# A change to a kernel

A Trainium2 kernel in raw Bass. Each change is traced through the code before it is run; then its result is given, and at the end why.

## The inputs

From the reference program:

~~~python
kernel_name = 'mk_adj_seq_d2_adj_128_4e14c1'
~~~

The reference program's inputs, by name, type and shape:

~~~text
x: float32 [8, 2048, 128]
adj: float32 [8, 2048, 2048]
L0_gnn_W1: float32 [128, 128]
L0_gnn_b1: float32 [128]
L0_gnn_W2: float32 [128, 128]
L0_gnn_b2: float32 [128]
L0_gnn_W3: float32 [128, 128]
L0_gnn_b3: float32 [128]
L1_gnn_W_w: float32 [128, 128]
L1_gnn_W_b: float32 [128]
L1_gnn_A: float32 [128, 128]
L1_gnn_gate_w: float32 [256, 1]
L1_gnn_gate_b: float32 [1]
~~~

## The kernel

This version passes the check below. Parts that the changes do not touch are left out, as marked.

~~~python
from contextlib import ExitStack
import concourse.bass as bass
from concourse import mybir
ALU = mybir.AluOpType
ACT = mybir.ActivationFunctionType
F32 = mybir.dt.float32
F32R = mybir.dt.float32r
BF16 = mybir.dt.bfloat16
AX_X = mybir.AxisListType.X
P = 128
N = 2048
Q = 4
C = 32
T = N // P
G = 4
TG = T // G
CH = N // G
L = 3
EPS = 1e-6
NEG = -9000000000000000.0
# ... lines 21 to 33 stand in the diff
        order += [(layer, t, h) for t in range(T - 2) for h in range(2)]
# ... lines 35 to 45 stand in the diff
    return max(u for u, (l, _, h) in enumerate(UNITS) if l == layer and h == g // 2)
def stage_count(v, slot):
    return sum(1 for w in range(v + 1) if w % NSTG == slot)
STAGES = [stage_count(NV - 1, s) for s in range(NSTG)]
def gnn_kernel(nc, x, adj, W1, b1, W2, b2, W3, b3, W_w, W_b, A, gate_w, gate_b, out):
    B = x.shape[0]
    nc.disable_value_cache = True
    with ExitStack() as ctx:
        def sem(name):
            return ctx.enter_context(nc.semaphore(name))
        base = (nc.sbuf_base + 63) // 64 * 64
        top = [base]
        def place(nbytes):
            at = top[0]
            top[0] += (nbytes + 31) // 32 * 32
            assert top[0] <= nc.sbuf_usable_end
            return at
        def sb(name, shape, dt, offset):
            return nc.alloc_sbuf_tensor_at(name, shape, dt, offset=offset)
        adj_t = sb("adj_t", [P, T, N], F32, place(T * N * 4))
        blk = [place(N * 4) for _ in range(4)]
        ring0 = place(RINGC * N * 4)
        feat = sb("feat", [P, T, P], F32, blk[0])
        deg_rows = sb("deg_rows", [P, 2, HALF], F32, blk[1])
        xs_hi = sb("xs_hi", [P, T, P], F32R, blk[2])
        xs_lo = sb("xs_lo", [P, T, P], F32R, blk[3])
        ut_lo = sb("ut_lo", [P, T, P], F32R, blk[0])
        ht_hi = sb("ht_hi", [P, N], F32R, blk[1])
# ... lines 74 to 85 stand in the diff
        mask = sb("mask", [P, HALF], BF16, pair0)
        h_in = [sb(f"h_in{s}", [P, P], F32, place(P * 4)) for s in range(2)]
        h_norm = [sb(f"h_norm{s}", [P, P], F32, place(P * 4)) for s in range(2)]
        w_sb = sb("w_sb", [P, L, P], F32, place(L * P * 4))
        ww_t = sb("ww_t", [P, P], F32, place(P * 4))
        sw_t = sb("sw_t", [P, P], F32, place(P * 4))
        ident = sb("ident", [P, P], F32, place(P * 4))
        bias = sb("bias", [P, L + 1, P], F32, place((L + 1) * P * 4))
        columns = sb("columns", [P, 15 + 8 * T], F32, place((15 + 8 * T) * 4))
        taken = [0]
        def cols(n):
# ... lines 97 to 99 left out
        gate = cols(2)
        gb = cols(1)
        deg_part = cols(2 * T).rearrange("p (t h) -> p t h", h=2)
        deg, root, newton, dinv = cols(T), cols(T), cols(T), cols(T)
        top_half, top_full, neg_top, total, inv_total = ([cols(1), cols(1)] for _ in range(5))
        coef_x, coef = cols(T), cols(T)
# ... lines 106 to 108 left out
        ps_z = [ctx.enter_context(nc.psum_tensor(f"ps_z{g}", [P, CH], F32)) for g in range(G)]
        ps_e = ctx.enter_context(nc.psum_tensor("ps_e", [P, N], F32))
        def bank(g):
            return ps_e[:, g * CH:(g + 1) * CH]
        x4_dram = nc.dram_tensor("x4_dram", (P, N), F32, kind="Internal").ap()
        h_dram = nc.dram_tensor("h_dram", (P, N), F32, kind="Internal").ap()
        s_const = sem("s_const")
        s_ident0, s_ident = sem("s_ident0"), sem("s_ident")
        s_wt, s_sym, s_wc, s_sw, s_swc = sem("s_wt"), sem("s_sym"), sem("s_wc"), sem("s_sw"), sem("s_swc")
        s_x = sem("s_x")
        s_rows = [sem(f"s_rows{s}") for s in range(2)]
        s_deg = sem("s_deg")
# ... lines 121 to 127 stand in the diff
        s_spill = [sem(f"s_spill{g}") for g in range(G)]
        s_xt, s_xtc = sem("s_xt"), sem("s_xtc")
# ... lines 130 to 140 stand in the diff
        s_rel, s_cg, s_coef0, s_coef, s_gt = (sem("s_rel"), sem("s_cg"), sem("s_coef0"),
                                              sem("s_coef"), sem("s_gt"))
        s_back = [sem(f"s_back{s}") for s in range(2)]
        s_diff, s_res = sem("s_diff"), sem("s_res")
        s_out = sem("s_out")
        s_met_dve, s_met_sp = sem("s_met_dve"), sem("s_met_sp")
        def natural(ap, g):
            return ap.rearrange("p (q g x) -> p g q x", q=Q, g=G)[:, g]
        def chunk_of_unit(buf, g):
            return buf[:, :, (g % 2) * P:(g % 2 + 1) * P]
        def half_columns(t, h):
            return adj_t[:, t].rearrange("p (q h x) -> p h q x", q=Q, h=2)[:, h]
        def by_tile(ap):
            return ap.rearrange("p (q s c) -> p q s c", q=Q, s=TG)
        def tile_major(ap):
            return ap.rearrange("p (s q c) -> p q s c", q=Q, s=TG)
        def by_quadrant(ap):
            return ap.rearrange("p (q x) -> p q x", q=Q)
        def tiles(buf, g):
            return buf[:, g * TG:(g + 1) * TG].rearrange("p s f -> p (s f)")
        def node_rows(dram, quadrant, t0, t1):
            per = N // Q
            return dram[quadrant * per + t0 * C:quadrant * per + t1 * C].rearrange("(t c) f -> c t f", c=C)
        bias_in = [b1, b2, b3, W_b]
        N_CONST = 5 + len(bias_in) + 4
        def settle(eng, passed):
            eng.sem_inc(passed, 1)
        def load_x(sp, b):
            for q in range(Q):
                sp.dma_start(feat[q * C:(q + 1) * C], node_rows(x[b], q, 0, T)).then_inc(s_x, 16)
        def load_rows(sp, b, k, first=False):
            for d in range(DEG_UNITS):
                if d >= 2 or not first:
                    sp.wait_ge(s_deg, DEG_UNITS * k + max(d - 1, 0))
                t, h = d // 2, d % 2
                for q in range(Q):
                    row = q * (N // Q) + t * C
                    sp.dma_start(deg_rows[q * C:(q + 1) * C, d % 2],
                                 adj[b, row:row + C, h * HALF:(h + 1) * HALF]).then_inc(s_rows[d % 2], 16)
        def load_stage(sp, b, k, v, first=False):
            if v >= NSTG or not first:
                sp.wait_ge(s_turned, NV * k + max(v - NSTG + 1, 0))
            J, r = v // (N // ROWS), v % (N // ROWS)
            for q in range(Q):
# ... lines 185 to 223 stand in the diff
            nc.scalar.activation(deg_rows[:, d % 2], deg_rows[:, d % 2], ACT.Copy,
                                 accum_out=deg_part[:, d // 2, d % 2:d % 2 + 1]).then_inc(s_deg, 1)
# ... lines 226 to 301 stand in the diff
                    act.wait_ge(s_pv, T * b + t - 1)
# ... lines 303 to 316 stand in the diff
            dve.wait_ge(s_stage[slot], 16 * Q * (STAGES[slot] * k + stage_count(v, slot)))
            dst = adj_t[:, J * TG:(J + 1) * TG, r * ROWS:(r + 1) * ROWS].rearrange("p t (n r) -> p t n r", r=C)
            src = stage[slot][:].rearrange("p n (t c) -> p t n c", t=TG)
            nc.vector.transpose(dst, src).then_inc(s_turned, 1)
        def degrees(dve, k):
            dve.wait_ge(s_deg, DEG_UNITS * (k + 1))
            nc.vector.scalar_tensor_tensor(out=deg[:], in0=deg_part[:, :, 0], scalar=EPS, in1=deg_part[:, :, 1],
                                           op0=ALU.add, op1=ALU.add).then_inc(s_dsum, 1)
        def inverse_root(dve, k):
            dve.wait_ge(s_root, k + 1)
            nc.vector.reciprocal(root[:], root[:]).then_inc(s_newton, 1)
            dve.wait_ge(s_newton, 4 * k + 1)
            nc.vector.tensor_tensor(newton[:], root[:], root[:], ALU.mult).then_inc(s_newton, 1)
            dve.wait_ge(s_newton, 4 * k + 2)
            nc.vector.tensor_tensor(newton[:], newton[:], deg[:], ALU.mult).then_inc(s_newton, 1)
            dve.wait_ge(s_newton, 4 * k + 3)
# ... lines 333 to 349 stand in the diff
            dve.wait_ge(s_zw, i + 1)
            for s in range(TG):
                t = g * TG + s
                yp = bank(g)[:, s * P:(s + 1) * P]
                last = nc.vector.scalar_tensor_tensor(out=yp, in0=yp, scalar=dinv[:, t:t + 1],
                                                      in1=bias[:, layer], op0=ALU.mult, op1=ALU.add)
            last.then_inc(s_affine, 1)
            dve.wait_ge(s_affine, i + 1)
            if layer < L - 1:
                nc.vector.scalar_tensor_tensor(out=tiles(feat, g), in0=bank(g), scalar=0.0, in1=tiles(feat, g),
# ... lines 360 to 378 stand in the diff
                    out=natural(ht_lo[:], g), in0=by_quadrant(bank(g)), scalar=wb_col[:, 0:1],
                    in1=natural(ht_hi[:], g).bitcast(F32),
                    op0=ALU.add, op1=ALU.subtract).then_inc(s_htlo, 1)
            for g in range(G):
                dve.wait_ge(s_uthi, G * b + g + 1)
                dve.wait_ge(s_spill[g], 16 * b + 16)
# ... lines 385 to 404 stand in the diff
                    dve.wait_ge(s_exp, T * b + t - 1)
                for h in range(2):
                    cols = slice(h * HALF, (h + 1) * HALF)
                    if h == 1 or t > 0:
                        dve.wait_ge(s_top, 2 * T * b + 2 * t + h)
                    nc.vector.tensor_scalar(mask[:], adj_t[:, t, cols], 0.0, NEG, ALU.is_le,
                                            ALU.mult).then_inc(s_mask, 1)
                    dve.wait_ge(s_mask, 2 * T * b + 2 * t + h + 1)
                    dve.wait_ge(s_e, 2 * T * b + 2 * t + h + 1)
                    settle(dve, s_met_dve)
                    nc.vector.tensor_tensor_reduce(
                        out=r[:, cols], in0=ps_e[:, cols], in1=mask[:], scale=1.0,
                        scalar=LOWEST if h == 0 else top_half[t % 2][:], op0=ALU.add, op1=ALU.max,
                        accum_out=(top_half if h == 0 else top_full)[t % 2][:]).then_inc(s_top, 1)
# ... lines 419 to 428 stand in the diff
                dve.wait_ge(s_exp, T * b + t + 1)
# ... lines 430 to 519 stand in the diff
                    banks = (2 * h, 2 * h + 1)
                    for g in banks:
                        nc.tensor.matmul(bank(g), ut_lo[:, t], ht_hi[:, g * CH:(g + 1) * CH], start=True, stop=False)
                    for g in banks:
                        nc.tensor.matmul(bank(g), ut_hi[:, t], ht_hi[:, g * CH:(g + 1) * CH], start=False, stop=False)
                    for g in banks:
                        last = nc.tensor.matmul(bank(g), ut_hi[:, t], ht_lo[:, g * CH:(g + 1) * CH],
                                                start=False, stop=True)
                    last.then_inc(s_e, 1)
# ... lines 529 to 571 stand in the diff
            sp.dma_start(raw_ww[:], W_w).then_inc(s_const, 16)
            sp.dma_start(raw_a[:], A).then_inc(s_const, 16)
            for i, w in enumerate((W1, W2, W3)):
                sp.dma_start(w_sb[:, i], w).then_inc(s_const, 16)
            for i, row in enumerate(bias_in):
                sp.dma_start(bias[:, i], row.partition_broadcast(P)).then_inc(s_const, 16)
            sp.dma_start(wb_col[:, 0:1], W_b.rearrange("(p o) -> p o", o=1)).then_inc(s_const, 16)
            for i in range(2):
                sp.dma_start(gate[:, i:i + 1], gate_w[i * P:(i + 1) * P]).then_inc(s_const, 16)
            sp.dma_start(gb[:], gate_b.partition_broadcast(P)).then_inc(s_const, 16)
            load_x(sp, 0)
            for v in range(NSTG):
                load_stage(sp, 0, 0, v, first=True)
# ... lines 585 to 604 stand in the diff
            nc.vector.tensor_copy(ww_t[:], bank(0)[:, 0:P]).then_inc(s_wc, 1)
            nc.vector.tensor_tensor(a_sym[:], bank(0)[:, P:2 * P], raw_a[:], ALU.add).then_inc(s_sym, 1)
            dve.wait_ge(s_sw, 1)
            nc.vector.tensor_copy(sw_t[:], bank(1)[:, 0:P]).then_inc(s_swc, 1)
            nc.vector.tensor_copy(wb_col[:, 1:2], bank(1)[:, P:P + 1]).then_inc(s_swc, 1)
            for v in range(NV):
# ... lines 611 to 617 stand in the diff
            pe.wait_ge(s_ident, 1)
            nc.tensor.transpose(bank(0)[:, 0:P], raw_ww[:], ident[:])
            nc.tensor.transpose(bank(0)[:, P:2 * P], raw_a[:], ident[:]).then_inc(s_wt, 1)
            pe.wait_ge(s_sym, 1)
            nc.tensor.matmul(bank(1)[:, 0:P], raw_ww[:], a_sym[:], start=True, stop=True)
# ... lines 623 to 629 stand in the diff
    import numpy as _np
    import concourse.bacc as _bacc
    from concourse import mybir as _mybir
    from concourse.bass_utils import run_bass_kernel_spmd as _run
# ... lines 634 to 644 left out
~~~

## The check

Each version is built for the chip and then run in the instruction-level simulator with its race detector on. The run must end, and the outputs must be finite and agree with the reference within bounds. A version can fail by a data race, a semaphore race, a deadlock, NaN or inf, wrong values, a read of memory that it has not written, or a refusal by the build. The simulator fills memory that was never written with NaN and refuses most reads of bytes that still belong to an earlier tile.

## Change 1, to the kernel above

~~~diff
--- before.py
+++ after.py
@@ -21,13 +21,14 @@
 LOWEST = -3.4e38
 NU = L * T * 2
 HALF = N // 2
-RINGU = 3
 ROWS = 256
 NB = ROWS // C
 NV = (N // ROWS) * G
+PER_J = N // ROWS
 NSTG = 3
 RINGC = 3
 DEG_UNITS = 2 * T
+SHARED = (0, T - 1)
 def unit_order():
     order = []
     for layer in range(L):
@@ -35,11 +36,19 @@
         order += [(layer, t, h) for h in range(2) for t in (T - 2, T - 1)]
     return order
 UNITS = unit_order()
-ON_POOL = [u % 4 == 1 for u in range(NU)]
+UL = NU // L
+ON_POOL = [u % 2 == 1 if u < UL else u % 12 in (1, 3, 6, 8, 11) for u in range(NU)]
+HI_ON_DVE = [ON_POOL[u] and u >= UL for u in range(NU)]
 POOL_PER_GRAPH = sum(ON_POOL)
 DVE_PER_GRAPH = NU - POOL_PER_GRAPH
-def lo_count(u, pool):
-    return sum(1 for v in range(u + 1) if ON_POOL[v] == pool)
+HI_DVE_PER_GRAPH = sum(HI_ON_DVE)
+HI_ACT_PER_GRAPH = NU - HI_DVE_PER_GRAPH
+RING3 = 20
+BUFFER = [(1, 2, 0)[u % 3] if u < RING3 else (1, 2, 0, 3)[u % 4] for u in range(NU)]
+def before(u):
+    return max((v for v in range(u) if BUFFER[v] == BUFFER[u]), default=None)
+def count(u, chosen):
+    return sum(1 for v in range(u + 1) if chosen[v])
 def last_unit(layer, t):
     return max(u for u, (l, s, _) in enumerate(UNITS) if l == layer and s == t)
 def chunk_done(layer, g):
@@ -74,12 +83,14 @@
         ht_lo = sb("ht_lo", [P, N], F32R, blk[2])
         ut_hi = sb("ut_hi", [P, T, P], F32R, blk[3])
         gathered = sb("gathered", [P, T, P], F32, blk[1])
-        a_hi = [sb(f"a_hi{s}", [P, Q, 2 * P], F32R, ring0 + s * N * 4) for s in range(RINGU)]
-        a_lo = [sb(f"a_lo{s}", [P, Q, 2 * P], F32R, ring0 + s * N * 4 + HALF * 4) for s in range(RINGU)]
         prob = [sb(f"prob{s}", [P, N], F32, ring0 + s * N * 4) for s in range(RINGC)]
         x4_t = sb("x4_t", [P, T, P], F32, ring0 + 1 * N * 4)
         h_rows = sb("h_rows", [P, T, P], F32, ring0 + 2 * N * 4)
-        stage = [sb(f"stage{s}", [P, NB, P], F32, place(NB * P * 4)) for s in range(NSTG)]
+        stage0 = place(NSTG * NB * P * 4)
+        stage = [sb(f"stage{s}", [P, NB, P], F32, stage0 + s * NB * P * 4) for s in range(NSTG)]
+        pieces = [ring0 + s * N * 4 for s in range(RINGC)] + [stage0]
+        a_hi = [sb(f"a_hi{s}", [P, Q, 2 * P], F32R, at) for s, at in enumerate(pieces)]
+        a_lo = [sb(f"a_lo{s}", [P, Q, 2 * P], F32R, at + HALF * 4) for s, at in enumerate(pieces)]
         pair0, pair1 = place(CH * 4), place(CH * 4)
         z_sb = [sb("z_sb0", [P, CH], F32, pair0), sb("z_sb1", [P, CH], F32, pair1)]
         x4_back = [sb("x4_back0", [P, CH], F32, pair0), sb("x4_back1", [P, CH], F32, pair1)]
@@ -121,7 +132,8 @@
         s_dsum, s_root, s_newton, s_dinv = sem("s_dsum"), sem("s_root"), sem("s_newton"), sem("s_dinv")
         s_stage = [sem(f"s_stage{s}") for s in range(NSTG)]
         s_turned = sem("s_turned")
-        s_hi, s_lo_dve, s_lo_pool = sem("s_hi"), sem("s_lo_dve"), sem("s_lo_pool")
+        s_hi_act, s_hi_dve = sem("s_hi_act"), sem("s_hi_dve")
+        s_lo_dve, s_lo_pool = sem("s_lo_dve"), sem("s_lo_pool")
         s_unit = sem("s_unit")
         s_zsb, s_zw, s_affine, s_h = sem("s_zsb"), sem("s_zw"), sem("s_affine"), sem("s_h")
         s_xhi, s_xlo = sem("s_xhi"), sem("s_xlo")
@@ -130,11 +142,11 @@
         s_ht, s_hthi, s_htlo = sem("s_ht"), sem("s_hthi"), sem("s_htlo")
         s_ut, s_uthi, s_utlo = sem("s_ut"), sem("s_uthi"), sem("s_utlo")
         s_hr, s_hrc = sem("s_hr"), sem("s_hrc")
-        s_hspill = sem("s_hspill")
+        s_hspill = [sem(f"s_hspill{g}") for g in range(G)]
         s_cx, s_cxc = sem("s_cx"), sem("s_cxc")
         s_e = sem("s_e")
         s_mask, s_top, s_neg = sem("s_mask"), sem("s_top"), sem("s_neg")
-        s_exp, s_prob = sem("s_exp"), sem("s_prob")
+        s_exp, s_prob, s_prob_dve = sem("s_exp"), sem("s_prob"), sem("s_prob_dve")
         s_inv, s_hnorm = sem("s_inv"), sem("s_hnorm")
         s_hin = [sem(f"s_hin{s}") for s in range(2)]
         s_pv = sem("s_pv")
@@ -185,39 +197,38 @@
                 col = q * (N // Q) + J * P
                 src = adj[b, r * ROWS:(r + 1) * ROWS, col:col + P].rearrange("(n c) j -> c n j", c=C)
                 sp.dma_start(stage[v % NSTG][q * C:(q + 1) * C], src).then_inc(s_stage[v % NSTG], 16)
-        def sync_graph(sp, b, more):
+        def sync_end(sp, b):
+            for g in range(G):
+                if g == 0:
+                    sp.wait_ge(s_top, 2 * T * b + 2 * T)
+                if g >= 2:
+                    sp.wait_ge(s_diff, G * b + g - 1)
+                sp.dma_start(x4_back[g % 2][:], x4_dram[:, g * CH:(g + 1) * CH]).then_inc(s_back[g % 2], 16)
+            for g in range(G):
+                sp.wait_ge(s_diff, G * b + g + 1)
+                for q in range(Q):
+                    sp.dma_start(node_rows(out[b], q, g * TG, (g + 1) * TG),
+                                 gathered[q * C:(q + 1) * C, g * TG:(g + 1) * TG]).then_inc(s_out, 16)
+            sp.wait_ge(s_out, 16 * G * Q * b + 16 * G * Q)
+        def sync_layers(sp, b, end, more):
+            if end:
+                sync_end(sp, b - 1)
             if more:
                 load_rows(sp, b + 1, b + 1)
-                for v in range(NSTG):
-                    load_stage(sp, b + 1, b + 1, v)
             for g in range(G):
                 sp.wait_ge(s_h, 12 * b + 2 * G + g + 1)
                 sp.dma_start(x4_dram[:, g * CH:(g + 1) * CH], tiles(feat, g)).then_inc(s_spill[g], 16)
-            sp.wait_ge(s_hrc, G * b + G)
-            sp.dma_start(h_dram, h_rows[:].rearrange("p t f -> p (t f)")).then_inc(s_hspill, 16)
-            sp.wait_ge(s_hspill, 16 * b + 16)
+            for g in range(G):
+                sp.wait_ge(s_hrc, G * b + g + 1)
+                sp.dma_start(h_dram[:, g * CH:(g + 1) * CH], tiles(h_rows, g)).then_inc(s_hspill[g], 16)
+        def sync_attention(sp, b, more):
             if more:
-                for v in range(NSTG, 8):
-                    load_stage(sp, b + 1, b + 1, v)
-                for v in range(8, 27):
+                for v in range(27):
                     load_stage(sp, b + 1, b + 1, v)
                 sp.wait_ge(s_e, 2 * T * b + 2 * T)
                 load_x(sp, b + 1)
                 for v in range(27, NV):
                     load_stage(sp, b + 1, b + 1, v)
-            for g in range(G):
-                sp.wait_ge(s_spill[g], 16 * b + 16)
-                if g == 0:
-                    sp.wait_ge(s_top, 2 * T * b + 2 * T)
-                if g >= 2:
-                    sp.wait_ge(s_diff, G * b + g - 1)
-                sp.dma_start(x4_back[g % 2][:], x4_dram[:, g * CH:(g + 1) * CH]).then_inc(s_back[g % 2], 16)
-            for g in range(G):
-                sp.wait_ge(s_res, G * b + g + 1)
-                for q in range(Q):
-                    sp.dma_start(node_rows(out[b], q, g * TG, (g + 1) * TG),
-                                 gathered[q * C:(q + 1) * C, g * TG:(g + 1) * TG]).then_inc(s_out, 16)
-            sp.wait_ge(s_out, 16 * G * Q * b + 16 * G * Q)
             settle(sp, s_met_sp)
         def sum_rows(act, k, d):
             act.wait_ge(s_rows[d % 2], 16 * Q * T * k + 16 * Q * (d // 2 + 1))
@@ -226,76 +237,104 @@
         def degree_root(act, k):
             act.wait_ge(s_dsum, k + 1)
             nc.scalar.activation(root[:], deg[:], ACT.Sqrt).then_inc(s_root, 1)
-        def split_x(act, b, layer, g):
-            if layer == 0:
+        def split_x(act, b, layer, t):
+            if layer == 0 and t == 0:
                 act.wait_ge(s_x, 16 * Q * b + 16 * Q)
                 act.wait_ge(s_dinv, b + 1)
-            else:
-                act.wait_ge(s_h, 12 * b + (layer - 1) * G + g + 1)
-                act.wait_ge(s_unit, NU * b + last_unit(layer - 1, g * TG + TG - 1) + 1)
-            for t in range(g * TG, (g + 1) * TG):
-                last = nc.scalar.activation(xs_hi[:, t], feat[:, t], ACT.Copy, scale=dinv[:, t:t + 1])
-            last.then_inc(s_xhi, 1)
-        def make_hi(act, b, u):
+            elif layer > 0:
+                act.wait_ge(s_h, 12 * b + (layer - 1) * G + t // TG + 1)
+                act.wait_ge(s_unit, NU * b + last_unit(layer - 1, t) + 1)
+            nc.scalar.activation(xs_hi[:, t], feat[:, t], ACT.Copy, scale=dinv[:, t:t + 1]).then_inc(s_xhi, 1)
+        def wait_buffer(eng, b, end, u):
+            layer, t, _ = UNITS[u]
+            if before(u) is not None:
+                eng.wait_ge(s_unit, NU * b + before(u) + 1)
+            elif BUFFER[u] < RINGC and end:
+                eng.wait_ge(s_pv, T * b - RINGC + 1 + u)
+            if layer == 0:
+                eng.wait_ge(s_turned, NV * b + (NV if BUFFER[u] == RINGC else PER_J * (t // TG) + PER_J))
+        def make_hi(act, b, end, u):
             layer, t, h = UNITS[u]
-            if u >= RINGU:
-                act.wait_ge(s_unit, NU * b + u - RINGU + 1)
-            if layer == 0:
-                act.wait_ge(s_turned, NV * b + 8 * (t // TG) + 8)
-            nc.scalar.activation(a_hi[u % RINGU][:], half_columns(t, h), ACT.Copy).then_inc(s_hi, 1)
-        def move_z(act, b, layer, g):
+            wait_buffer(act, b, end, u)
+            nc.scalar.activation(a_hi[BUFFER[u]][:], half_columns(t, h), ACT.Copy).then_inc(s_hi_act, 1)
+        def move_z(act, b, end, layer, g):
             i = layer * G + g
             act.wait_ge(s_unit, NU * b + chunk_done(layer, g) + 1)
+            if i == 0 and end:
+                act.wait_ge(s_diff, G * b)
             if i >= 2:
                 act.wait_ge(s_zw, 12 * b + i - 1)
             nc.scalar.activation(tile_major(z_sb[g % 2][:]), by_tile(ps_z[g][:]), ACT.Copy).then_inc(s_zsb, 1)
-        def scalar_graph(act, b, more):
-            for g in range(G):
-                split_x(act, b, 0, g)
+        def scalar_end(act, b):
+            act.wait_ge(s_pv, T * b + T)
+            for g in range(G):
+                nc.scalar.activation(tile_major(tiles(gathered, g)), by_tile(ps_z[g][:]), ACT.Relu).then_inc(s_rel, 1)
+        def scalar_layers(act, b, end, more):
+            split_x(act, b, 0, 0)
+            if end:
+                scalar_end(act, b - 1)
+            for t in range(1, TG):
+                split_x(act, b, 0, t)
             summed = 0
             for u in range(NU):
-                make_hi(act, b, u)
-                layer, t, h = UNITS[u]
-                if more and u % 3 == 2:
+                layer, since = UNITS[u][0], u % UL
+                if layer == 0 and since in (4, 8, 12):
+                    for t in range(since, since + TG):
+                        split_x(act, b, 0, t)
+                if layer > 0:
+                    if since == 1:
+                        move_z(act, b, end, layer - 1, 0)
+                        move_z(act, b, end, layer - 1, 1)
+                    if since == 3:
+                        split_x(act, b, layer, 0)
+                        move_z(act, b, end, layer - 1, 2)
+                        move_z(act, b, end, layer - 1, 3)
+                        for t in range(1, TG):
+                            split_x(act, b, layer, t)
+                    if since in (6, 10, 14):
+                        for t in range(since - 2, since - 2 + TG):
+                            split_x(act, b, layer, t)
+                if not HI_ON_DVE[u]:
+                    make_hi(act, b, end, u)
+                if more and u > UL - 6 and u % 2 == 0 and summed < DEG_UNITS:
                     sum_rows(act, b + 1, summed)
                     summed += 1
-                for g in range(G):
-                    if chunk_done(layer, g) + 1 == u:
-                        pass
-                if u == chunk_done(layer, 0) + 2 or u == chunk_done(layer, 2):
-                    first = 0 if u == chunk_done(layer, 0) + 2 else 2
-                    if first == 2:
-                        for g in range(2):
-                            pass
-                if u % (NU // L) == NU // L - 1:
-                    for g in range(G):
-                        move_z(act, b, layer, g)
-                    if layer < L - 1:
-                        for g in range(G):
-                            split_x(act, b, layer + 1, g)
-            for g in range(G):
+            for g in range(G):
+                move_z(act, b, end, L - 1, g)
+            while more and summed < DEG_UNITS:
+                sum_rows(act, b + 1, summed)
+                summed += 1
+            def transposed(g):
                 act.wait_ge(s_xt, G * b + g + 1)
                 nc.scalar.activation(tiles(x4_t, g), ps_z[g][:], ACT.Copy).then_inc(s_xtc, 1)
-            for g in range(G):
+            def h_transposed(g):
                 act.wait_ge(s_ht, G * b + g + 1)
-                if g == 0 and more:
-                    act.wait_ge(s_deg, DEG_UNITS * (b + 2))
-                elif g == 0:
+                if g == 0 and not more:
                     act.wait_ge(s_out, 16 * G * Q * b)
                 nc.scalar.activation(natural(ht_hi[:], g), by_quadrant(bank(g)), ACT.Identity,
                                      bias=wb_col[:, 0:1]).then_inc(s_hthi, 1)
+            transposed(0)
+            for g in range(G):
+                if g + 1 < G:
+                    transposed(g + 1)
+                h_transposed(g)
             for g in range(G):
                 act.wait_ge(s_ut, G * b + g + 1)
                 nc.scalar.activation(tiles(ut_hi, g), ps_z[g][:], ACT.Identity,
                                      bias=wb_col[:, 1:2]).then_inc(s_uthi, 1)
+        def scalar_attention(act, b, more):
+            def load_h(t):
+                act.wait_ge(s_hspill[t // TG], 16 * b + 16)
+                if t >= 2:
+                    act.wait_ge(s_hnorm, T * b + t - 1)
+                act.dma_start(h_in[t % 2][:], h_dram[:, t * P:(t + 1) * P]).then_inc(s_hin[t % 2], 16)
             for t in range(T):
                 act.wait_ge(s_neg, T * b + t + 1)
                 nc.scalar.activation(prob[t % RINGC][:], prob[t % RINGC][:], ACT.Exp, bias=neg_top[t % 2][:],
                                      accum_out=total[t % 2][:]).then_inc(s_exp, 1)
                 if t == 0:
-                    act.wait_ge(s_hspill, 16 * b + 16)
-                    for s in range(2):
-                        act.dma_start(h_in[s][:], h_dram[:, s * P:(s + 1) * P]).then_inc(s_hin[s], 16)
+                    load_h(0)
+                    load_h(1)
                 act.wait_ge(s_hin[t % 2], 16 * (T // 2) * b + 16 * (t // 2 + 1))
                 act.wait_ge(s_inv, T * b + t + 1)
                 if t >= 2:
@@ -303,14 +342,9 @@
                 nc.scalar.activation(h_norm[t % 2][:], h_in[t % 2][:], ACT.Copy,
                                      scale=inv_total[t % 2][:]).then_inc(s_hnorm, 1)
                 if t + 2 < T:
-                    act.wait_ge(s_hnorm, T * b + t + 1)
-                    act.dma_start(h_in[t % 2][:], h_dram[:, (t + 2) * P:(t + 3) * P]).then_inc(s_hin[t % 2], 16)
+                    load_h(t + 2)
                 if more and t == 8:
                     degree_root(act, b + 1)
-            act.wait_ge(s_pv, T * b + T)
-            for g in range(G):
-                nc.scalar.activation(tile_major(tiles(gathered, g)), by_tile(ps_z[g][:]), ACT.Relu).then_inc(s_rel, 1)
-            act.wait_ge(s_diff, G * b + G)
         def turn(dve, k, v):
             J, r = v // (N // ROWS), v % (N // ROWS)
             slot = v % NSTG
@@ -333,17 +367,22 @@
             nc.vector.tensor_scalar(newton[:], newton[:], -0.5, 1.5, ALU.mult, ALU.add).then_inc(s_newton, 1)
             dve.wait_ge(s_newton, 4 * k + 4)
             nc.vector.tensor_tensor(dinv[:], newton[:], root[:], ALU.mult).then_inc(s_dinv, 1)
-        def split_x_lo(dve, b, layer, g):
-            dve.wait_ge(s_xhi, 12 * b + layer * G + g + 1)
-            for t in range(g * TG, (g + 1) * TG):
-                last = nc.vector.scalar_tensor_tensor(out=xs_lo[:, t], in0=feat[:, t], scalar=dinv[:, t:t + 1],
-                                                      in1=xs_hi[:, t].bitcast(F32), op0=ALU.mult,
-                                                      op1=ALU.subtract)
-            last.then_inc(s_xlo, 1)
+        def split_x_lo(dve, b, layer, t):
+            dve.wait_ge(s_xhi, L * T * b + layer * T + t + 1)
+            nc.vector.scalar_tensor_tensor(out=xs_lo[:, t], in0=feat[:, t], scalar=dinv[:, t:t + 1],
+                                           in1=xs_hi[:, t].bitcast(F32), op0=ALU.mult,
+                                           op1=ALU.subtract).then_inc(s_xlo, 1)
+        def make_hi_dve(dve, b, end, u):
+            _, t, h = UNITS[u]
+            wait_buffer(dve, b, end, u)
+            nc.vector.tensor_copy(a_hi[BUFFER[u]][:], half_columns(t, h)).then_inc(s_hi_dve, 1)
         def make_lo(eng, ops, b, u, signal):
-            layer, t, h = UNITS[u]
-            eng.wait_ge(s_hi, NU * b + u + 1)
-            ops.tensor_tensor(a_lo[u % RINGU][:], half_columns(t, h), a_hi[u % RINGU][:].bitcast(F32),
+            _, t, h = UNITS[u]
+            if HI_ON_DVE[u]:
+                eng.wait_ge(s_hi_dve, HI_DVE_PER_GRAPH * b + count(u, HI_ON_DVE))
+            else:
+                eng.wait_ge(s_hi_act, HI_ACT_PER_GRAPH * b + u + 1 - count(u, HI_ON_DVE))
+            ops.tensor_tensor(a_lo[BUFFER[u]][:], half_columns(t, h), a_hi[BUFFER[u]][:].bitcast(F32),
                               ALU.subtract).then_inc(signal, 1)
         def epilogue(dve, b, layer, g):
             i = 12 * b + layer * G + g
@@ -360,19 +399,61 @@
                                                op0=ALU.max, op1=ALU.add).then_inc(s_h, 1)
             else:
                 nc.vector.tensor_tensor(tiles(feat, g), bank(g), tiles(feat, g), ALU.add).then_inc(s_h, 1)
-        def vector_graph(dve, b, more):
-            for g in range(G):
-                split_x_lo(dve, b, 0, g)
+        def end_gate(dve, b):
+            dve.wait_ge(s_cg, b + 1)
+            nc.vector.scalar_tensor_tensor(out=coef[:], in0=bank(3)[:, 0:T], scalar=gb[:], in1=coef_x[:],
+                                           op0=ALU.add, op1=ALU.add).then_inc(s_coef, 1)
+        def end_chunk(dve, b, g):
+            if g == 0:
+                dve.wait_ge(s_coef, b + 1)
+            dve.wait_ge(s_gt, G * b + g + 1)
+            dve.wait_ge(s_back[g % 2], 32 * b + 16 * (g // 2 + 1))
+            back = x4_back[g % 2]
+            nc.vector.tensor_tensor(back[:], back[:], bank(g), ALU.subtract).then_inc(s_coef0, 1)
+            dve.wait_ge(s_coef0, G * b + g + 1)
+            for s in range(TG):
+                t = g * TG + s
+                last = nc.vector.scalar_tensor_tensor(out=gathered[:, t], in0=back[:, s * P:(s + 1) * P],
+                                                      scalar=coef[:, t:t + 1], in1=bank(g)[:, s * P:(s + 1) * P],
+                                                      op0=ALU.mult, op1=ALU.add)
+            last.then_inc(s_diff, 1)
+        def vector_end(dve, b):
+            end_gate(dve, b)
+            for g in range(G):
+                end_chunk(dve, b, g)
+        def vector_layers(dve, b, end, more):
             for u in range(NU):
+                layer, since = UNITS[u][0], u % UL
+                if layer == 0:
+                    if since in (0, 4, 8, 12):
+                        for t in range(since, since + TG):
+                            split_x_lo(dve, b, 0, t)
+                    if end and since % 2 == 1 and since < 2 * PER_J:
+                        if since == 1:
+                            dve.wait_ge(s_prob, T * b)
+                        turn(dve, b, NV - PER_J + since // 2)
+                    if end and since == 17:
+                        end_gate(dve, b - 1)
+                    if end and since in (21, 23, 25, 27):
+                        end_chunk(dve, b - 1, (since - 21) // 2)
+                else:
+                    if since == 0:
+                        epilogue(dve, b, layer - 1, 0)
+                        epilogue(dve, b, layer - 1, 1)
+                        for t in range(TG):
+                            split_x_lo(dve, b, layer, t)
+                    if since in (3, 6):
+                        epilogue(dve, b, layer - 1, since // 3 + 1)
+                    if since in (5, 8, 11):
+                        g = (since - 2) // 3
+                        for t in range(g * TG, (g + 1) * TG):
+                            split_x_lo(dve, b, layer, t)
+                if u + 1 < NU and HI_ON_DVE[u + 1]:
+                    make_hi_dve(dve, b, end, u + 1)
                 if not ON_POOL[u]:
                     make_lo(dve, nc.vector, b, u, s_lo_dve)
-                layer = UNITS[u][0]
-                if u % (NU // L) == NU // L - 1:
-                    for g in range(G):
-                        epilogue(dve, b, layer, g)
-                    if layer < L - 1:
-                        for g in range(G):
-                            split_x_lo(dve, b, layer + 1, g)
+            for g in range(G):
+                epilogue(dve, b, L - 1, g)
             for g in range(G):
                 dve.wait_ge(s_hthi, G * b + g + 1)
                 nc.vector.scalar_tensor_tensor(
@@ -385,20 +466,18 @@
                 nc.vector.scalar_tensor_tensor(out=tiles(ut_lo, g), in0=ps_z[g][:], scalar=wb_col[:, 1:2],
                                                in1=tiles(ut_hi, g).bitcast(F32), op0=ALU.add,
                                                op1=ALU.subtract).then_inc(s_utlo, 1)
-            for g in range(G):
+        def vector_attention(dve, b, more):
+            def rows_of_h(g):
                 dve.wait_ge(s_hr, G * b + g + 1)
                 for s in range(TG):
-                    last = nc.vector.tensor_tensor(h_rows[:, g * TG + s], bank(g)[:, s * P:(s + 1) * P],
+                    last = nc.vector.tensor_tensor(h_rows[:, g * TG + s], ps_z[g][:, s * P:(s + 1) * P],
                                                    bias[:, L], ALU.add)
                 last.then_inc(s_hrc, 1)
-            dve.wait_ge(s_cx, b + 1)
-            nc.vector.tensor_copy(coef_x[:], ps_z[0][:, 0:T]).then_inc(s_cxc, 1)
-            if more:
-                degrees(dve, b + 1)
             for t in range(T):
                 r = prob[t % RINGC]
-                if t == 1:
-                    dve.wait_ge(s_hspill, 16 * b + 16)
+                if t == 2:
+                    for g in range(G):
+                        dve.wait_ge(s_hspill[g], 16 * b + 16)
                 if t >= RINGC:
                     dve.wait_ge(s_pv, T * b + t - RINGC + 1)
                 if t >= 2:
@@ -419,10 +498,17 @@
                 dve.wait_ge(s_top, 2 * T * b + 2 * t + 2)
                 nc.vector.tensor_scalar(neg_top[t % 2][:], top_full[t % 2][:], -1.0, None,
                                         ALU.mult).then_inc(s_neg, 1)
+                if t == 0:
+                    for g in range(G):
+                        rows_of_h(g)
+                    dve.wait_ge(s_cx, b + 1)
+                    nc.vector.tensor_copy(coef_x[:], ps_z[0][:, 0:T]).then_inc(s_cxc, 1)
+                    if more:
+                        degrees(dve, b + 1)
                 if more and t >= TG:
                     for v in (2 * (t - TG), 2 * (t - TG) + 1):
-                        if v % 8 == 0:
-                            dve.wait_ge(s_prob, T * b + TG * (v // 8) + TG)
+                        if v % PER_J == 0:
+                            dve.wait_ge(s_prob, T * b + TG * (v // PER_J) + TG)
                         turn(dve, b + 1, v)
                 if more and t == 9:
                     inverse_root(dve, b + 1)
@@ -430,90 +516,101 @@
                 if t >= 2:
                     dve.wait_ge(s_hnorm, T * b + t - 1)
                 nc.vector.reciprocal(inv_total[t % 2][:], total[t % 2][:]).then_inc(s_inv, 1)
-            if more:
-                dve.wait_ge(s_prob, T * b + T)
-                for v in range(24, NV):
-                    turn(dve, b + 1, v)
-            dve.wait_ge(s_cg, b + 1)
-            nc.vector.scalar_tensor_tensor(out=coef[:], in0=bank(3)[:, 0:T], scalar=gb[:], in1=coef_x[:],
-                                           op0=ALU.add, op1=ALU.add).then_inc(s_coef, 1)
-            dve.wait_ge(s_coef, b + 1)
-            for g in range(G):
-                dve.wait_ge(s_gt, G * b + g + 1)
-                dve.wait_ge(s_back[g % 2], 32 * b + 16 * (g // 2 + 1))
-                back = x4_back[g % 2]
-                nc.vector.tensor_tensor(back[:], back[:], bank(g), ALU.subtract).then_inc(s_coef0, 1)
-                dve.wait_ge(s_coef0, G * b + g + 1)
-                for s in range(TG):
-                    t = g * TG + s
-                    last = nc.vector.scalar_tensor_tensor(out=gathered[:, t], in0=back[:, s * P:(s + 1) * P],
-                                                          scalar=coef[:, t:t + 1],
-                                                          in1=bank(g)[:, s * P:(s + 1) * P],
-                                                          op0=ALU.mult, op1=ALU.add)
-                last.then_inc(s_diff, 1)
-                dve.wait_ge(s_diff, G * b + g + 1)
-                dve.sem_inc(s_res, 1)
-        def gather_unit(pe, b, u):
+                if t in SHARED:
+                    nc.vector.tensor_tensor(r[:, HALF:], r[:, HALF:], adj_t[:, t, HALF:],
+                                            ALU.mult).then_inc(s_prob_dve, 1)
+        def gather_unit(pe, b, end, u):
             layer, t, h = UNITS[u]
-            if t == 0 and h == 0:
-                pe.wait_ge(s_xlo, 12 * b + layer * G + 1)
-            elif t % TG == 0 and h == 0:
-                pe.wait_ge(s_xlo, 12 * b + layer * G + t // TG + 1)
+            if h == 0:
+                pe.wait_ge(s_xlo, L * T * b + layer * T + t + 1)
             if t == 0 and layer > 0:
                 pe.wait_ge(s_zsb, 12 * b + (layer - 1) * G + 2 * h + 2)
-            signal = s_lo_pool if ON_POOL[u] else s_lo_dve
-            per = POOL_PER_GRAPH if ON_POOL[u] else DVE_PER_GRAPH
-            pe.wait_ge(signal, per * b + lo_count(u, ON_POOL[u]))
-            hi, lo = a_hi[u % RINGU], a_lo[u % RINGU]
-            g0 = 2 * h
-            for g in (g0, g0 + 1):
+            elif t == 0 and end:
+                pe.wait_ge(s_rel, G * b - 2 + 2 * h)
+            if ON_POOL[u]:
+                pe.wait_ge(s_lo_pool, POOL_PER_GRAPH * b + count(u, ON_POOL))
+            else:
+                pe.wait_ge(s_lo_dve, DVE_PER_GRAPH * b + u + 1 - count(u, ON_POOL))
+            hi, lo = a_hi[BUFFER[u]], a_lo[BUFFER[u]]
+            pair = (2 * h, 2 * h + 1)
+            for g in pair:
                 nc.tensor.matmul(ps_z[g][:], xs_lo[:, t], chunk_of_unit(hi, g), start=t == 0, stop=False)
-            for g in (g0, g0 + 1):
+            for g in pair:
                 nc.tensor.matmul(ps_z[g][:], xs_hi[:, t], chunk_of_unit(hi, g), start=False, stop=False)
-            for g in (g0, g0 + 1):
+            for g in pair:
                 last = nc.tensor.matmul(ps_z[g][:], xs_hi[:, t], chunk_of_unit(lo, g), start=False,
                                         stop=t == T - 1)
             last.then_inc(s_unit, 1)
-        def weight_z(pe, b, layer, g):
+        def weight_z(pe, b, end, layer, g):
             pe.wait_ge(s_zsb, 12 * b + layer * G + g + 1)
             if layer > 0:
                 pe.wait_ge(s_h, 12 * b + (layer - 1) * G + g + 1)
+            elif end and g == 0:
+                pe.wait_ge(s_diff, G * b)
             for s in range(TG):
                 last = nc.tensor.matmul(bank(g)[:, s * P:(s + 1) * P], z_sb[g % 2][:, s * P:(s + 1) * P],
                                         w_sb[:, layer], start=True, stop=True)
             last.then_inc(s_zw, 1)
-        def tensor_graph(pe, b, more):
+        def tensor_gate(pe, b):
+            pe.wait_ge(s_rel, G * b + G)
+            pe.wait_ge(s_top, 2 * T * b + 2 * T)
+            for t in range(T):
+                last = nc.tensor.matmul(bank(3)[:, t:t + 1], gathered[:, t], gate[:, 1:2], start=True, stop=True)
+            last.then_inc(s_cg, 1)
+        def tensor_rows(pe, b):
+            for g in range(G):
+                if g == 3:
+                    pe.wait_ge(s_coef, b + 1)
+                for s in range(TG):
+                    last = nc.tensor.transpose(bank(g)[:, s * P:(s + 1) * P], gathered[:, g * TG + s], ident[:])
+                last.then_inc(s_gt, 1)
+        def tensor_end(pe, b):
+            tensor_gate(pe, b)
+            tensor_rows(pe, b)
+        def tensor_layers(pe, b, end, more):
             for u in range(NU):
-                gather_unit(pe, b, u)
-                layer = UNITS[u][0]
-                if u % (NU // L) == NU // L - 1:
-                    for g in range(G):
-                        weight_z(pe, b, layer, g)
-            for g in range(G):
+                layer, since = UNITS[u][0], u % UL
+                if since == UL - 1:
+                    weight_z(pe, b, end, layer, 0)
+                    weight_z(pe, b, end, layer, 1)
+                gather_unit(pe, b, end, u)
+                if since == UL - 1:
+                    weight_z(pe, b, end, layer, 2)
+                    weight_z(pe, b, end, layer, 3)
+                if end and u == 14:
+                    tensor_gate(pe, b - 1)
+                if end and u == 18:
+                    tensor_rows(pe, b - 1)
+            def transpose_x(g):
                 pe.wait_ge(s_h, 12 * b + 2 * G + g + 1)
                 for s in range(TG):
                     last = nc.tensor.transpose(ps_z[g][:, s * P:(s + 1) * P], feat[:, g * TG + s], ident[:])
                 last.then_inc(s_xt, 1)
-            for g in range(G):
+            transpose_x(0)
+            for g in range(G):
+                if g + 1 < G:
+                    transpose_x(g + 1)
                 pe.wait_ge(s_xtc, G * b + g + 1)
                 nc.tensor.matmul(bank(g), ww_t[:], tile_major(tiles(x4_t, g)), start=True, stop=True).then_inc(s_ht, 1)
             for g in range(G):
                 nc.tensor.matmul(ps_z[g][:], sw_t[:], tiles(x4_t, g), start=True, stop=True).then_inc(s_ut, 1)
-            for g in range(G):
-                pe.wait_ge(s_htlo, G * b + g + 1)
-                for s in range(TG):
-                    last = nc.tensor.matmul(bank(g)[:, s * P:(s + 1) * P], x4_t[:, g * TG + s], ww_t[:],
-                                            start=True, stop=True)
-                last.then_inc(s_hr, 1)
-            pe.wait_ge(s_utlo, G * b + 1)
-            for t in range(T):
-                last = nc.tensor.matmul(ps_z[0][:, t:t + 1], x4_t[:, t], gate[:, 0:1], start=True, stop=True)
-            last.then_inc(s_cx, 1)
+        def tensor_attention(pe, b, more):
+            def rows_of_h():
+                for g in range(G):
+                    pe.wait_ge(s_utlo, G * b + g + 1)
+                    for s in range(TG):
+                        last = nc.tensor.matmul(ps_z[g][:, s * P:(s + 1) * P], x4_t[:, g * TG + s], ww_t[:],
+                                                start=True, stop=True)
+                    last.then_inc(s_hr, 1)
+                pe.wait_ge(s_hrc, G * b + 1)
+                for t in range(T):
+                    last = nc.tensor.matmul(ps_z[0][:, t:t + 1], x4_t[:, t], gate[:, 0:1], start=True, stop=True)
+                last.then_inc(s_cx, 1)
             def scores(t):
                 if t % TG == 0:
                     pe.wait_ge(s_utlo, G * b + t // TG + 1)
                 if t == 0:
-                    pe.wait_ge(s_hrc, G * b + G)
+                    pe.wait_ge(s_htlo, G * b + G)
                 for h in range(2):
                     if t > 0:
                         pe.wait_ge(s_top, 2 * T * b + 2 * t - 1 + h)
@@ -529,43 +626,41 @@
             def gather(t):
                 if t == 0:
                     pe.wait_ge(s_cxc, b + 1)
-                    pe.wait_ge(s_utlo, G * b + G)
                 pe.wait_ge(s_prob, T * b + t + 1)
+                if t in SHARED:
+                    pe.wait_ge(s_prob_dve, len(SHARED) * b + SHARED.index(t) + 1)
                 pe.wait_ge(s_hnorm, T * b + t + 1)
                 for g in range(G):
                     last = nc.tensor.matmul(ps_z[g][:], h_norm[t % 2][:], natural(prob[t % RINGC][:], g),
                                             start=t == 0, stop=t == T - 1)
                 last.then_inc(s_pv, 1)
             scores(0)
+            rows_of_h()
             scores(1)
             for t in range(T):
                 if t + 2 < T:
                     scores(t + 2)
                 gather(t)
-            pe.wait_ge(s_rel, G * b + G)
-            pe.wait_ge(s_top, 2 * T * b + 2 * T)
-            for t in range(T):
-                last = nc.tensor.matmul(bank(3)[:, t:t + 1], gathered[:, t], gate[:, 1:2], start=True, stop=True)
-            last.then_inc(s_cg, 1)
-            for g in range(G):
-                if g == 3:
-                    pe.wait_ge(s_coef, b + 1)
-                for s in range(TG):
-                    last = nc.tensor.transpose(bank(g)[:, s * P:(s + 1) * P], gathered[:, g * TG + s], ident[:])
-                last.then_inc(s_gt, 1)
-            pe.wait_ge(s_diff, G * b + G)
-        def pool_graph(pool, b, more):
+        def pool_layers(pool, b, end, more):
             for u in range(NU):
                 if ON_POOL[u]:
                     make_lo(pool, nc.gpsimd, b, u, s_lo_pool)
+        def pool_attention(pool, b, more):
             for t in range(T):
                 pool.wait_ge(s_exp, T * b + t + 1)
-                r = prob[t % RINGC]
-                nc.gpsimd.tensor_tensor(r[:], r[:], adj_t[:, t], ALU.mult).then_inc(s_prob, 1)
-        def graphs(eng, body):
-            with eng.Fori(0, B - 1) as b:
-                body(eng, b, True)
-            body(eng, B - 1, False)
+                cols = slice(0, HALF if t in SHARED else N)
+                r = prob[t % RINGC][:, cols]
+                nc.gpsimd.tensor_tensor(r, r, adj_t[:, t, cols], ALU.mult).then_inc(s_prob, 1)
+        def graphs(eng, layers, attention, end):
+            layers(eng, 0, False, True)
+            with eng.Fori(0, B - 2) as b:
+                attention(eng, b, True)
+                layers(eng, b + 1, True, True)
+            attention(eng, B - 2, True)
+            layers(eng, B - 1, True, False)
+            attention(eng, B - 1, False)
+            if end is not None:
+                end(eng, B - 1)
         block = ctx.enter_context(nc.Block())
         @block.sync
         def _(sp):
@@ -585,20 +680,20 @@
             load_rows(sp, 0, 0, first=True)
             for v in range(NSTG, NV):
                 load_stage(sp, 0, 0, v, first=True)
-            graphs(sp, sync_graph)
+            graphs(sp, sync_layers, sync_attention, sync_end)
         @block.scalar
         def _(act):
             for d in range(DEG_UNITS):
                 sum_rows(act, 0, d)
             degree_root(act, 0)
-            graphs(act, scalar_graph)
+            graphs(act, scalar_layers, scalar_attention, scalar_end)
         @block.gpsimd
         def _(pool):
             nc.gpsimd.memset(ident[:], 0.0).then_inc(s_ident0, 1)
             pool.wait_ge(s_ident0, 1)
             nc.gpsimd.affine_select(out=ident[:], in_=ident[:], compare_op=ALU.not_equal, fill=1.0, base=0,
                                     pattern=[[-1, P]], channel_multiplier=1).then_inc(s_ident, 1)
-            graphs(pool, pool_graph)
+            graphs(pool, pool_layers, pool_attention, None)
         @block.vector
         def _(dve):
             dve.wait_ge(s_wt, 1)
@@ -611,7 +706,7 @@
                 turn(dve, 0, v)
             degrees(dve, 0)
             inverse_root(dve, 0)
-            graphs(dve, vector_graph)
+            graphs(dve, vector_layers, vector_attention, vector_end)
         @block.tensor
         def _(pe):
             pe.wait_ge(s_const, 16 * N_CONST)
@@ -623,7 +718,7 @@
             nc.tensor.matmul(bank(1)[:, P:P + 1], a_sym[:], wb_col[:, 0:1], start=True,
                              stop=True).then_inc(s_sw, 1)
             pe.wait_ge(s_swc, 2)
-            graphs(pe, tensor_graph)
+            graphs(pe, tensor_layers, tensor_attention, tensor_end)
 _INS = ["x", "adj", "L0_gnn_W1", "L0_gnn_b1", "L0_gnn_W2", "L0_gnn_b2", "L0_gnn_W3", "L0_gnn_b3",
         "L1_gnn_W_w", "L1_gnn_W_b", "L1_gnn_A", "L1_gnn_gate_w", "L1_gnn_gate_b"]
 def kernel(**inputs):
~~~

### Trace

1. Hunks in order.
   - Constants: `PER_J` = 8, `SHARED` = (0, 15), `UL` = 32, `ON_POOL`, `HI_ON_DVE`, `BUFFER` (3 buffers, then 4 from unit 20).
   - Allocation: one `stage0` piece; `a_hi[3]`/`a_lo[3]` alias the stages.
   - Semaphores: `s_hi` split in two; `s_hspill` per chunk; `s_prob_dve`.
   - SP: graph split into `sync_end`, `sync_layers`, `sync_attention`.
   - ACT: per-tile `split_x`, `wait_buffer`, delayed `move_z`, `scalar_end`, `load_h`.
   - DVE: per-tile `split_x_lo`, `make_hi_dve`, interleaved epilogues, turns and end chunks; `rows_of_h` now in `ps_z`.
   - PE: gate and rows moved into the next graph; `weight_z` around unit 31; `rows_of_h` after `scores(0)`.
   - Pool: half of the product at t = 0 and 15.
   - `graphs`: software pipeline around `Fori(0, B - 2)`.

2. Buffers. A stage is 8·128·4 = 4096 bytes, and `a_hi` is 4·256·4 = 4096, so buffer 3 covers stages 0 and 1 of the 12288-byte piece; the total is unchanged. Is a stage still needed when unit 23, the first on buffer 3, is written? `wait_buffer` waits `s_turned` ≥ NV·b + 32, so every stage of graph b has been read. The reverse: `load_stage(b+1, v=0)` follows SP's wait on `s_hrc`, which DVE raises after PE's `rows_of_h`, later than all units. Closed both ways.

3. Ring reuse. `before(20)` = 18 (buffer 1), `before(21)` = 19, `before(22)` = 17, `before(24)` = 20. For units 0, 1, 2 with `end`, buffers 1, 2, 0 were last used by `prob` at t = 13, 14, 15; the waits are T·b−2, T·b−1, T·b on `s_pv`, exactly those gathers. Closed.

4. Last turns. Attention turns v = 0..23 at t = 4..15; layers turn 24 + since//2 for since 1, 3 .. 15, so 24..31. Does DVE overwrite adjacency tile 15 while its own shared product reads it? Before since 1, DVE's `split_x_lo` for t = 1..3 needs `s_xhi` from ACT after `scalar_end`, which waited `s_pv` ≥ T·b; PE's last gather waited `s_prob_dve`. `s_prob` covers Pool. SP's load 31 needs 29 turns, reached at since 9; load 27 needs 25, reached at since 1, while 24 to 26 were issued before `load_x`. No cycle.

5. Layer boundary, u = 31 to 35. PE at unit 31 first runs `weight_z` 0 and 1, needing `s_zsb`; ACT supplies it at u = 33, needing only unit 29. ACT before that skips hi 32 (32 % 12 = 8, on DVE). DVE issues hi 32 during u = 31 (needs unit 28, done), then waits at u = 32 for `s_zw` 1 and 2. ACT at u = 35 splits tile 0 (`s_h` chunk 0), then moves chunks 2 and 3, needing unit 31, whose lo is on Pool with hi from ACT at u = 31. Then tiles 1..3 are split and DVE passes. No cycle.

6. Middle of a layer. DVE at u = 37 waits for tiles 4..7, which ACT splits at u = 38. ACT must first make hi 36, needing unit 32; hi 37 is DVE's, issued at u = 36. At u = 40 DVE needs ACT at 42, past hi 41, needing unit 37: its hi came from DVE at 36 and its lo from Pool. At u = 43 ACT must reach 46, past hi 45, needing unit 41, whose lo DVE made at 41. In layer 2, u = 69 needs ACT at 70 (hi 69 needs unit 65, lo on DVE at 65); u = 72 needs 74 (hi 72 needs unit 68, hi from DVE at 67); u = 75 needs 78 (hi 77 needs unit 73, hi from DVE at 72). Each need lies behind the blocked engine. Unit 63: hi from DVE at 62. Closed.

7. End work inside layer 0. PE gates after unit 14, DVE's `end_gate` at since 17 waits `s_cg`; lo 14 is DVE's own earlier work. PE's rows after unit 18 wait `s_coef` at chunk 3. DVE chunks at 21, 23, 25, 27 need `s_back`; SP needs `s_top` and, for chunk 2, the first `s_diff`. ACT's first `sum_rows` at u = 28 needs SP past `s_out`, so past the fourth `s_diff` at since 27, whose earlier hi values ACT has already made. Closed.

8. `blk[1]`: `ht_hi`, `gathered`, `deg_rows`. `scalar_end` writes after `s_pv` T·b+T, after all scores. Row loads follow `s_out`. The removed wait `act.wait_ge(s_deg, DEG_UNITS * (b + 2))` stood before ACT's `ht_hi` write: is that now an unordered second write by ACT? Sums run at u = 28, 30 .. 90, exactly 32. Later ACT hi copies signal `s_hi_act`, and ACT later waits `s_unit` and `s_ht` behind them; the Trainium skill calls the ScalarE queue strict FIFO and says engine-attached updates fire on completion. The chain therefore orders the sums. For the last graph `s_out` is waited directly.

9. Other aliases. `load_x` writes `feat` over `ut_lo` after all `s_e`; `split_x` writes `xs_hi` over `ht_lo` after `s_x`, so after those scores. `x4_back` over `mask` waits the last `s_top`; `z_sb` over `x4_back` waits `s_diff` G·b. SP no longer waits `s_spill` before reading `x4_dram`, but `s_top` follows DVE's waits on every `s_spill[g]`. `h_rows` is overwritten at t = 2 after all four `s_hspill`; `x4_t` at t = 1 after DVE's `s_cx`.

10. PSUM. Layer 0 restarts `ps_z` after `s_rel` G·b−2 or G·b, the ACT reads of chunks 0,1 or 2,3. `weight_z` waits `s_diff` before rewriting `ps_e`. `rows_of_h` rewrites `ps_z[g]` after `s_utlo`; the gate column reuses `ps_z[0]` after its `s_hrc`; `gather(0)` waits `s_cxc`, which follows all DVE reads. `scores(0)` waits all `s_htlo`. The Trainium skill makes a collision two engines on one bank and quadrant; every pair here has a wait.

11. Counts and operands. `s_xhi`/`s_xlo` run L·T = 48 per graph in both producer and waits. `HI_ON_DVE` is a subset of `ON_POOL`, so DVE's lo always uses `s_hi_act` with matching count. `load_h(t)` waits `s_hnorm` T·b+t−1, the read of tile t−2 in that slot. The new DVE copy and product have SBUF operands starting at partition 0; Pool touches no PSUM. Graph indices in the loop reach b+2 ≤ B−1.

12. Weighing. No fault was found. The riskiest new access is buffer 3 over live staging memory, closed by `eng.wait_ge(s_turned, NV * b + (NV if BUFFER[u] == RINGC else ...))` on one side and SP's `s_hrc` wait on the other. What remains open is a missed cycle in the dense interleaving. The forecast is a pass.

Verdict before the run: it passes the check (chance of passing: 81 in 100).

### Result

The version passed the check.

## Why change 1 passed

A near version deadlocked:

~~~text
DeadlockException: Deadlock detected!
simulate(): machine quiescent with 15 timeline(s) still parked — deadlock:
  Core 0: DVE waits for ACT, ACT waits for PE, PE waits for DVE.
  The program has branches, so an instruction said to be still to come may never run.
  Core 0: DVE is stuck at I-10033 (TensorTensor, kernel.py:385): s_hi_act (Sem120) is 87 and must be >= 88. ACT I-4870 (Activation, kernel.py:259) adds 1 on each pass of its loop, and ACT is stuck in that loop at I-17988; 137 more instructions would add to it.
[cut]
~~~

From that version to this one (the hunks that bear on the fault; 2 others are left out):

~~~diff
--- before.py
+++ after.py
@@ -400,9 +400,10 @@
             else:
                 nc.vector.tensor_tensor(tiles(feat, g), bank(g), tiles(feat, g), ALU.add).then_inc(s_h, 1)
+        def end_gate(dve, b):
+            dve.wait_ge(s_cg, b + 1)
+            nc.vector.scalar_tensor_tensor(out=coef[:], in0=bank(3)[:, 0:T], scalar=gb[:], in1=coef_x[:],
+                                           op0=ALU.add, op1=ALU.add).then_inc(s_coef, 1)
         def end_chunk(dve, b, g):
             if g == 0:
-                dve.wait_ge(s_cg, b + 1)
-                nc.vector.scalar_tensor_tensor(out=coef[:], in0=bank(3)[:, 0:T], scalar=gb[:], in1=coef_x[:],
-                                               op0=ALU.add, op1=ALU.add).then_inc(s_coef, 1)
                 dve.wait_ge(s_coef, b + 1)
             dve.wait_ge(s_gt, G * b + g + 1)
@@ -431,6 +433,8 @@
                             dve.wait_ge(s_prob, T * b)
                         turn(dve, b, NV - PER_J + since // 2)
-                    if end and since in (19, 21, 23, 25):
-                        end_chunk(dve, b - 1, (since - 19) // 2)
+                    if end and since == 17:
+                        end_gate(dve, b - 1)
+                    if end and since in (21, 23, 25, 27):
+                        end_chunk(dve, b - 1, (since - 21) // 2)
                 else:
                     if since == 0:
@@ -548,5 +552,5 @@
                                         w_sb[:, layer], start=True, stop=True)
             last.then_inc(s_zw, 1)
-        def tensor_end(pe, b):
+        def tensor_gate(pe, b):
             pe.wait_ge(s_rel, G * b + G)
             pe.wait_ge(s_top, 2 * T * b + 2 * T)
@@ -554,4 +558,5 @@
                 last = nc.tensor.matmul(bank(3)[:, t:t + 1], gathered[:, t], gate[:, 1:2], start=True, stop=True)
             last.then_inc(s_cg, 1)
+        def tensor_rows(pe, b):
             for g in range(G):
                 if g == 3:
@@ -571,5 +579,7 @@
                     weight_z(pe, b, end, layer, 3)
                 if end and u == 14:
-                    tensor_end(pe, b - 1)
+                    tensor_gate(pe, b - 1)
+                if end and u == 18:
+                    tensor_rows(pe, b - 1)
             def transpose_x(g):
                 pe.wait_ge(s_h, 12 * b + 2 * G + g + 1)
~~~

The tightest place is the tail of the previous graph, which now runs inside layer 0. `tensor_rows` stops at chunk 3 on `pe.wait_ge(s_coef, b + 1)`, and DVE supplies `s_coef`.

In the near version PE ran gate and rows together after unit 14. DVE produced `s_coef` only at since 19, after its `make_lo` of unit 18. The hi half of unit 18 goes to buffer 1, last used by unit 15 (`before(18)` = 15), so ACT waits for unit 15, which PE had not started.

The message fits exactly. `HI_DVE_PER_GRAPH` is 27, so `HI_ACT_PER_GRAPH` is 96 − 27 = 69. In graph 1, 69 + 18 + 1 = 88 names unit 18, and 87 means hi 0 to 17 were made. ACT's I-17988 is likely its wait for unit 15.

Here `if end and since == 17:` runs `end_gate` needing only `s_cg`, raised after unit 14, and DVE work up to unit 16, whose hi needs unit 13. PE goes on through units 15 to 18 before `if end and u == 18:`. By then `s_coef` needs nothing from PE beyond the gate, and hi 18 gets its buffer. The rule, a cycle of waits, comes from the code; the message confirms it.

The trace in hindsight. The forecast was right. Step 7 decided it: the gate after unit 14, `end_gate` at since 17 and the rows after unit 18 are the lines that break the cycle. It closed them with "lo 14 is DVE's own earlier work" and did not test that hi 18 needs unit 15, so the margin was left unmeasured. Step 12 ranked buffer 3 as riskiest, while the near version's run points to this handshake.

One clause of the trace is false, without harm: step 5 says that ACT's move at u = 33 needs "only unit 29", but `move_z` also waits `s_diff` ≥ G·b under `if i == 0 and end:`. DVE raises that at since 27, before the boundary, so the conclusion of step 5 stands.

The pass settles, for the simulator, step 12's doubt about "a missed cycle in the dense interleaving". Step 8 infers the order of the sums from FIFO issue and completion updates; the pass shows no race in the simulator and leaves the chip unproved.

To carry over. When one graph's tail is interleaved into the next graph's units, take each wait that stalls PE and check that its producer's earlier work needs no ring buffer still to be freed by a unit behind that stall.
